# A change to a kernel

A Trainium2 kernel in raw Bass for eight cores. Each change is traced through the code before it is run; then its result is given, and at the end why.

## The inputs

From the reference program:

~~~python
kernel_name = 'mk_prb_d1_jaxref_1024_9348d3'
~~~

The reference program's inputs, by name, type and shape, before any split over the cores:

~~~text
L0_attn_h_t: float32 [8, 2048, 1024]
L0_attn_W_DQ: float32 [1024, 32]
L0_attn_b_DQ: float32 [32]
L0_attn_W_UQ: float32 [32, 1024]
L0_attn_b_UQ: float32 [1024]
L0_attn_W_DKV: float32 [1024, 32]
L0_attn_b_DKV: float32 [32]
L0_attn_W_UK: float32 [32, 1024]
L0_attn_b_UK: float32 [1024]
L0_attn_W_UV: float32 [32, 1024]
L0_attn_b_UV: float32 [1024]
L0_attn_W_QR: float32 [32, 256]
L0_attn_b_QR: float32 [256]
L0_attn_W_KR: float32 [1024, 32]
L0_attn_b_KR: float32 [32]
L0_attn_W_O: float32 [1024, 1024]
L0_attn_b_O: float32 [1024]
L0_ffn_router_w: float32 [8, 1024]
L0_ffn_router_b: float32 [8]
L0_ffn_temperature: float32 [1]
L0_ffn_wg: float32 [8, 1024, 2048]
L0_ffn_wp: float32 [8, 1024, 2048]
L0_ffn_wo: float32 [8, 2048, 1024]
~~~

## The kernel

This version passes the check below. Parts that the changes do not touch are left out, as marked.

~~~python
import math
import contextlib
import numpy as np
import ml_dtypes
import concourse.bass as bass
import concourse.mybir as mybir
F32 = mybir.dt.float32
BF16 = mybir.dt.bfloat16
F16 = mybir.dt.float16
I32 = mybir.dt.int32
AF = mybir.ActivationFunctionType
ALU = mybir.AluOpType
AX = mybir.AxisListType
D = 1024
# ... lines 15 to 22 left out
CAP = 544
# ... lines 24 to 32 left out
SEM_NAMES = (["qc", "qk", "qwo", "qc2", "xw", "xs", "yi", "wt", "wl", "sc", "as"]
             + ["x%d" % i for i in range(XSLOTS)]
             + ["al%d" % i for i in range(4)] + ["yg%d" % i for i in range(5)]
             + ["w%d" % i for i in range(NW)]
             + ["t_pre", "t_tr", "t_pj", "t_tm", "t_q", "t_s", "t_pv", "t_uz", "t_gt", "t_wp",
# ... lines 38 to 44 stand in the diff
GPOS = {"A1": 0, "A2": 1, "P1": 2, "P2": 3, "A3": 4, "P3": 5, "A4": 6}
# ... lines 46 to 52 stand in the diff
        for nm, o in GPOS.items():
            if n % GLEN == o:
                out.append((nm, n // GLEN))
    if n == A5POS:
        out.append(("A5", 0))
    if n == RKPOS:
        out.append(("RK", 0))
    if n == LSPOS:
        out.append(("LS", 0))
    return out
V_TILES = [0, 2, 4, 6, 8, 10, 12, 13, 14, 15]
def copied(i):
# ... lines 65 to 71 stand in the diff
    if e % 2 == 0 or ft not in YFT:
        return []
    i = 4 * (e // 2) + 2 * YFT.index(ft)
    return [i, i + 1]
def plan():
    where, before, last, order = {}, {}, {}, [0, 1, 2, 3]
    def use(u, allowed):
        k = [x for x in order if x in allowed][0]
        order.remove(k)
# ... lines 81 to 118 stand in the diff
    if k == "Q":
        return "v_q", i + 1
# ... lines 121 to 127 stand in the diff
        return "v_g", 10 * i + 8
    if k == "P3":
        return "s_g", 4 * i + 4
    if k == "RK":
        return "v_t", 27
    if k == "LS":
        return "v_ls", 3
    if k == "W":
# ... lines 136 to 138 left out
    if k == "X":
        return "v_x", 5 * i + use[2] + 1
    if k == "G":
        return "s_relu", 16 * i + use[2] + 1
    if k == "P":
        return "v_h", 16 * i + use[2] + 1
    return "v_ea", 5 * i + use[2] + 1
def build_nc(T):
    NT = T // 128
    NB = T // 512
    WHERE, BEFORE = plan()
# ... lines 150 to 152 left out
    dw = {}
    for nm, shp in [("wo_attn", [H * DK, D]), ("wg", [E, D, FF]), ("wp", [E, D, FF]), ("wexp", [E, FF, D]),
                    ("pw", [33, 4 * D]), ("pq", [33, H * DHR]), ("bo", [D]), ("pk", [128, KF])]:
        dw[nm] = nc.dram_tensor(nm, shp, F32, kind="ExternalInput").ap()
    dw["pb"] = nc.dram_tensor("pb", [128, 512], BF16, kind="ExternalInput").ap()
# ... lines 158 to 161 left out
    with contextlib.ExitStack() as stack:
        en = stack.enter_context
        S = {}
# ... lines 165 to 181 left out
        ]:
            S[nm] = en(nc.sbuf_tensor("s_" + nm, shp, dt)).ap()
        pb = en(nc.psum_tensor("psum8", [128, 4096], F32)).ap()
# ... lines 185 to 187 left out
        ring = S["ring"]
# ... lines 189 to 197 left out
        hT = S["moe"][:, 0:16 * CAP].rearrange("p (f t) -> p f t", f=16)
        xsb = S["moe"][:, 16 * CAP:16 * CAP + 5 * D].rearrange("p (j d) -> p j d", j=5)
        yg = [S["yg"][:, j, :] for j in range(4)]
        yg.append(S["moe"][:, 16 * CAP + 5 * D:16 * CAP + 7 * D].bitcast(F32))
        WO = ring[:, 8:10, :].rearrange("p a (c d) -> p (a c) d", d=D)
# ... lines 203 to 237 left out
        def bank(b, w=512):
            return pb[:, b * 512: b * 512 + w]
        def bankb(b, w=1024):
            return pbf[:, b * 1024: b * 1024 + w]
        def slot(k):
            return pb[:, k * 1024:(k + 1) * 1024]
        @block.sync
        def _(q):
# ... lines 246 to 249 left out
            q.dma_start(out=S["cb"], in_=dw["pb"]).then_inc(m["qc"], 16)
            q.dma_start(out=S["cf"], in_=dw["pk"][:, 0:KW]).then_inc(m["qc2"], 16)
            q.dma_start(out=wst, in_=dw["pk"][:, KW:KF].rearrange("p (k w) -> p k w", k=3)).then_inc(m["qc2"], 16)
            for i in range(2, XSLOTS):
                load_x(i)
            for i in range(NT):
                q.wait_ge(m["p_r"], i + 1)
                q.dma_start(out=dy[i * 128:(i + 1) * 128, :], in_=xin[:, i % XSLOTS, :]).then_inc(m["yi"], 16)
                q.dma_start(out=dxn[i * 128:(i + 1) * 128, :], in_=xn[:, i, :]).then_inc(m["xw"], 16)
                if i + XSLOTS < NT:
                    q.wait_ge(m["yi"], 16 * (i + 1))
                    load_x(i + XSLOTS)
            q.wait_ge(m["v_wt"], 3)
            q.dma_start(out=dwt.rearrange("(i p) e -> p i e", p=128), in_=gexv).then_inc(m["wt"], 16)
            for b in range(NB):
                q.wait_ge(m["sc"], 80 * (2 * b + 1))
                for k in range(4):
                    i = 4 * b + k
                    q.dma_start(out=yg[k], in_=dy[i * 128:(i + 1) * 128, :]).then_inc(m["al%d" % k], 16)
                for k in range(4):
                    i = 4 * b + k
                    q.wait_ge(m["v_y"], i + 1)
                    q.dma_start(out=dy[i * 128:(i + 1) * 128, :], in_=yg[k]).then_inc(m["as"], 16)
            q.wait_ge(m["yi"], 16 * NT)
# ... lines 274 to 277 left out
            with q.If(bad > 0):
# ... lines 279 to 286 left out
                for b in range(E * 4):
# ... lines 288 to 291 left out
                    for j in range(4):
                        n = 4 * b + j
                        q.wait_ge(m["r_so"], n + 1)
                        q.dma_start(out=dor2[n * 128:(n + 1) * 128, :], in_=S["yg"][:, 0, :]).then_inc(m["r_st"], 16)
# ... lines 296 to 303 left out
        def _(g):
            g.memset(warm, 0.0).then_inc(m["p_wm"], 1)
            g.dma_start(out=pre[0:33, 0:4096], in_=dw["pw"]).then_inc(m["qk"], 16)
            g.dma_start(out=S["c0"], in_=dw["bo"].rearrange("(o d) -> o d", o=1)).then_inc(m["qk"], 16)
            g.dma_start(out=S["Gt"][64:97, :, 32:64], in_=dw["pq"].rearrange("p (h c) -> p h c", h=8)).then_inc(m["qk"], 16)
            def load_w(e, i):
                w = NW * e + i
                dst = ring[:, w % NW, :]
                if i < 8:
                    hf, gp, ch = i // 4, (i % 4) // 2, i % 2
                    if e >= 1:
                        g.wait_ge(m["t_p" if gp else "t_g"], 16 * (e - 1) + 8 * hf + 8)
                    src = dw["wp" if gp else "wg"][e, :, hf * 1024:(hf + 1) * 1024]
                    g.dma_start(out=dst.rearrange("p (c f) -> p c f", c=4),
                                in_=src.rearrange("(p c) f -> p c f", c=8)[:, 4 * ch:4 * ch + 4, :]).then_inc(m["w%d" % i], 16)
                else:
                    k = i - 8
                    if e >= 1:
                        if k < 3:
                            g.wait_ge(m["t_wf"], 3 * (e - 1) + k + 1)
                        else:
                            g.wait_ge(m["t_o"], 5 * e)
                    src = dw["wexp"][e, k * 512:(k + 1) * 512, :]
                    g.dma_start(out=dst.rearrange("p (f d) -> p f d", f=4),
                                in_=src.rearrange("(f p) d -> p f d", p=128)).then_inc(m["w%d" % i], 16)
# ... lines 329 to 335 left out
                                         ).then_inc(m["xs"], 16)
            def gather_y(e):
                if e >= 1:
# ... lines 339 to 359 stand in the diff
                                     bounds_check=T - 1, oob_is_err=False).then_inc(m["sc"], 16)
            for i in range(NT):
                g.wait_ge(m["s_xn"], i + 1)
                g.tensor_scalar(xin[:, i % XSLOTS, :], xin[:, i % XSLOTS, :], S["rsd"][:, i, 1:2], S["nmr"][:, i:i + 1],
                                ALU.mult, ALU.add).then_inc(m["p_r"], 1)
# ... lines 365 to 367 left out
                if i == 12:
                    g.wait_ge(m["x3"], 32)
                    load_w(0, 0)
                    load_w(0, 1)
            g.wait_ge(m["w0"], 16)
# ... lines 373 to 382 stand in the diff
            g.tensor_tensor(oev.rearrange("p (k i) e -> p k i e", k=2),
                            S["oh"].rearrange("p k (i e) -> p k i e", e=8),
                            S["tok"].unsqueeze(1).broadcast_to([128, 2, NT, 8]), ALU.mult).then_inc(m["p_mv"], 1)
            g.wait_ge(m["p_mv"], 2)
            g.wait_ge(m["v_g"], 40)
            g.tensor_tensor(obv[:, 0:NT, :].rearrange("p j (e a) -> p j e a", a=5),
                            oev[:, 0:NT, :].unsqueeze(3).broadcast_to([128, NT, 8, 5]),
                            oa[:, 0:NT, :].unsqueeze(2).broadcast_to([128, NT, 8, 5]), ALU.mult).then_inc(m["p_mv"], 1)
# ... lines 391 to 406 stand in the diff
                if e >= 1:
                    gather_y(e)
# ... lines 409 to 416 stand in the diff
            g.wait_ge(m["v_fl"], 1)
            bad = g.value_load(S["fl"][0:1, 1:2])
            with g.If(bad > 0):
# ... lines 420 to 425 left out
                for b in range(E * 4):
                    e = b // 4
                    for k in range(4):
                        if b >= 1 or k >= 1:
                            g.wait_ge(m["r_vh"], 16 * b + 4 * k)
                        for i, nm in ((0, "wg"), (1, "wp")):
                            g.dma_start(out=rwc[:, i, :].rearrange("p (c f) -> p c f", c=8),
                                        in_=dw[nm][e, :, k * 512:(k + 1) * 512].rearrange("(p c) f -> p c f", c=8)
# ... lines 434 to 436 left out
                    for k in range(4):
                        g.dma_start(out=rwc[:, 2 + k, :].rearrange("p (f d) -> p f d", f=4),
                                    in_=dw["wexp"][e, k * 512:(k + 1) * 512, :].rearrange("(f p) d -> p f d", p=128)
                                    ).then_inc(m["r_wo"], 16)
                g.wait_ge(m["r_st"], 16 * E * 16)
                for i in range(NT):
# ... lines 443 to 449 left out
                    g.tensor_scalar(rgx[:, 0, :], rgx[:, 0, :], S["rsd"][:, i, 1:2], S["nmr"][:, i:i + 1],
                                    ALU.mult, ALU.add).then_inc(m["r_pr"], 1)
        @block.tensor
        def _(t):
# ... lines 454 to 477 left out
            def project(B):
# ... lines 479 to 485 left out
                else:
                    t.wait_ge(m["s_pj"], 2 * B)
# ... lines 488 to 492 left out
            def token_major(B):
                t.wait_ge(m["v_rt"], B + 1)
                t.wait_ge(m["s_pj"], 2 * B + 1)
# ... lines 496 to 508 left out
            for i in range(NT):
                t.wait_ge(m["s_xn"], i + 1)
# ... lines 511 to 536 left out
            def take(use):
                b = BEFORE[use]
                if b is not None:
                    sem, n = freed(b)
                    t.wait_ge(m[sem], n)
                elif WHERE[use] == 0:
                    t.wait_ge(m["v_tr"], copied(NT - 1)[0])
                    t.wait_ge(m["s_tr"], copied(NT - 1)[1])
                elif WHERE[use] == 1:
                    t.wait_ge(m["v_tm"], 2 * NB)
                elif WHERE[use] == 2:
                    t.wait_ge(m["v_pre"], 6)
                return WHERE[use]
            def q_proj(u):
                k = take(("Q", u))
                qb, gg = u // 2, u % 2
                if u == 0:
                    t.wait_ge(m["s_pj"], 2 * NB)
                for p in range(2):
                    h = 4 * gg + 2 * p
                    mm = t.matmul(pb[:, k * 1024 + p * 512:k * 1024 + (p + 1) * 512],
                                  S["Gt"][64:97, h:h + 2, :].rearrange("p h c -> p (h c)"),
                                  S["P96"][64:97, qb * 512:(qb + 1) * 512], start=True, stop=True)
                mm.then_inc(m["t_q"], 1)
            def scores(u, kt, p):
                n2 = 2 * (16 * u + kt) + p
                k = take(("S", n2))
                if kt == 0 and p == 0:
                    t.wait_ge(m["v_q"], u + 1)
                t.matmul(bank(2 * k), S["P96"][0:64, kt * 128:(kt + 1) * 128], S["qt"][0:64, u % 2, p, :],
                         start=True, stop=True)
                t.matmul(bank(2 * k + 1), S["kk2"][64:128, kt * 128:(kt + 1) * 128], S["qt"][64:128, u % 2, p, :],
                         start=True, stop=True).then_inc(m["t_s"], 1)
            def values(u, kt):
                n = 16 * u + kt
                t.wait_ge(m["s_ex"], 2 * n + 2)
                if kt == 0:
                    take(("U", u))
                    if u == 0:
                        t.wait_ge(m["v_tm"], 2 * NB)
                for b, w in ((6, S["ckt"][:, kt, :]), (7, S["onesb"][:, 0:32])):
                    for j in range(4):
                        mm = t.matmul(pb[32 * j:32 * j + 32, b * 512:(b + 1) * 512], w,
                                      S["Eb"][:, (2 * n + j // 2) % 4, (j % 2) * 512:(j % 2 + 1) * 512],
                                      start=(kt == 0), stop=(kt == 15))
                mm.then_inc(m["t_pv"], 1)
            def out_proj(i):
                k = take(("Y", i))
                t.wait_ge(m["v_un"], 2 * (i // 4) + 2)
# ... lines 586 to 592 left out
            def out_weights(i):
                k = take(("W", i))
                t.wait_ge(m["qwo"], 16)
                for dh in range(2):
                    if i < 2:
                        for h4 in range(4):
                            h = 4 * i + h4
                            mm = t.matmul(pb[32 * h4:32 * h4 + 32, (2 * k + dh) * 512:(2 * k + dh + 1) * 512],
                                          wuvT[:, h, 0:32], WO[:, h, dh * 512:(dh + 1) * 512], start=True, stop=True)
                    else:
                        for h in range(H):
                            mm = t.matmul(pb[0:1, (2 * k + dh) * 512:(2 * k + dh + 1) * 512], wuvT[:, h, 32:33],
                                          WO[:, h, dh * 512:(dh + 1) * 512], start=(h == 0), stop=(h == H - 1))
                mm.then_inc(m["t_wp"], 1)
            def gating(n2):
                for nm, it in gate_steps(n2):
# ... lines 609 to 613 left out
                    if nm == "P2":
                        k = take((nm, it))
# ... lines 616 to 619 left out
                    if nm == "P3":
                        k = take((nm, it))
# ... lines 622 to 625 left out
                    if nm == "RK":
                        k = take((nm, it))
# ... lines 628 to 635 left out
                    if nm == "LS":
                        k = take((nm, it))
# ... lines 638 to 642 left out
                                t.wait_ge(m["v_ob"], 2)
                            mm = t.matmul(pb[:, k * 1024:k * 1024 + 40], obh[:, :, j], obv[:, j, :],
                                          start=(j == 0), stop=(j == 2 * NT - 1))
# ... lines 646 to 662 stand in the diff
                    t.wait_ge(m["xs"], 5 * 16 * (e + 1))
                r = 128 if j < 4 else 32
                for c in range(8):
                    mm = t.transpose(bankb(2 * k)[:, c * 128:c * 128 + r], xsb[0:r, j, c:D:8], S["eyeb"][0:r, 0:r])
                mm.then_inc(m["t_x"], 1)
            def up(e, ft, i, nm, sem):
                k = take((nm, e, ft))
                for c in range(8):
                    wi = 4 * (ft // 8) + 2 * i + c // 4
                    if ft % 8 == 0 and c % 4 == 0:
                        t.wait_ge(m["w%d" % wi], 16 * (e + 1))
                    wt = ring[:, wi, :].rearrange("p (c f) -> p c f", c=4)
                    for th in range(2):
# ... lines 676 to 728 stand in the diff
            with t.If(bad > 0):
                for b in range(E * 4):
# ... lines 731 to 738 left out
                    for ft in range(16):
# ... lines 740 to 744 left out
                        for i, sem in ((0, "r_tg"), (1, "r_tp")):
                            wt = rwc[:, i, :].rearrange("p (c f) -> p c f", c=8)
                            for c in range(8):
                                mm = t.matmul(bank(i), wt[:, c, (ft % 4) * 128:(ft % 4 + 1) * 128], S["xT"][:, c, 0:512],
# ... lines 749 to 752 left out
                    for j in range(4):
# ... lines 754 to 756 left out
                        for f in range(16):
                            wt = rwc[:, 2 + f // 4, :].rearrange("p (f d) -> p f d", f=4)
                            for dh in range(2):
                                mm = t.matmul(bank(2 + dh), hT[:, f, j * 128:(j + 1) * 128],
                                              wt[:, f % 4, dh * 512:(dh + 1) * 512], start=(f == 0), stop=(f == 15))
# ... lines 762 to 801 left out
        def _(v):
# ... lines 803 to 825 left out
            def temperature():
# ... lines 827 to 830 left out
                v.tensor_scalar(S["rbB"], S["cf"][:, KR:KR + 8], tp[:, 2:3], None, ALU.mult).then_inc(m["v_t"], 1)
# ... lines 832 to 841 left out
            def norm(i):
                v.wait_ge(m["s_sd"], i + 1)
# ... lines 844 to 846 left out
                v.scalar_tensor_tensor(S["nmr"][:, i:i + 1], S["mv"][:, i, 0:1], -1.0, S["rsd"][:, i, 0:1],
                                       ALU.mult, ALU.mult).then_inc(m["v_nm"], 1)
# ... lines 849 to 889 left out
            def d1(it):
                v.wait_ge(m["v_g"], 10 * it)
                v.reduce_max(gs[:, :, 0:1], lav, axis=AX.X).then_inc(m["v_g"], 1)
                v.wait_ge(m["v_g"], 10 * it + 1)
                v.tensor_tensor(lav, lav, gs[:, :, 0:1].broadcast_to([128, NT, 8]), ALU.subtract).then_inc(m["v_g"], 1)
            def top2():
                n = [3]
                def after(k=None):
                    v.wait_ge(m["v_t"], n[0] if k is None else k)
# ... lines 899 to 904 left out
                v.wait_ge(m["s_g"], 13)
# ... lines 906 to 942 left out
            def ranks_of(k):
# ... lines 944 to 946 left out
                v.tensor_tensor(gexv, oh1, rk, ALU.mult).then_inc(m["v_g"], 1)
                v.tensor_tensor(lav, oh2, rk, ALU.mult).then_inc(m["v_g"], 1)
                v.tensor_copy(S["rk"], pb[:, o:o + 128]).then_inc(m["v_t"], 1)
                v.reduce_max(gs[0:1, 0, 7:8], pb[0:1, o + 512:o + 520], axis=AX.X).then_inc(m["v_t"], 1)
                r, a = S["rab"][:, 0], S["rab"][:, 1]
                v.wait_ge(m["v_g"], 32)
                v.reduce_sum(r[:, 0, :].unsqueeze(2), gexv, axis=AX.X).then_inc(m["v_g"], 1)
                v.reduce_sum(r[:, 1, :].unsqueeze(2), lav, axis=AX.X).then_inc(m["v_g"], 1)
# ... lines 955 to 958 left out
                for q in range(3):
                    v.wait_ge(m["v_g"], 35 + q)
                    v.scalar_tensor_tensor(a, r, 128.0 * (q + 2), a, ALU.is_ge, ALU.add).then_inc(m["v_g"], 1)
                v.wait_ge(m["v_g"], 38)
                rb = S["rb16"]
                v.scalar_tensor_tensor(rb.rearrange("p (k i) -> p k i", k=2), a, -128.0, r, ALU.mult, ALU.add
# ... lines 965 to 974 left out
                v.tensor_tensor(obv[:, NT:2 * NT, :].rearrange("p j (e a) -> p j e a", a=5),
                                oev[:, NT:2 * NT, :].unsqueeze(3).broadcast_to([128, NT, 8, 5]),
                                oa[:, NT:2 * NT, :].unsqueeze(2).broadcast_to([128, NT, 8, 5]), ALU.mult
                                ).then_inc(m["v_ob"], 1)
            def lists_of(k):
                o = k * 1024
                v.wait_ge(m["t_gt"], 11)
                v.tensor_scalar(S["lst"], pb[:, o:o + 40], -1.0, 0.0, ALU.add, ALU.max).then_inc(m["v_ls"], 1)
            def scatter_lists(k):
                o = k * 1024
                v.tensor_scalar(S["lz"], pb[:, o:o + 40], 0.0, float(2 * T), ALU.is_equal, ALU.mult).then_inc(m["v_ls"], 1)
                v.wait_ge(m["v_ls"], 2)
                v.scalar_tensor_tensor(S["lsts"], pb[:, o:o + 40], -1.0, S["lz"], ALU.add, ALU.add).then_inc(m["v_ls"], 1)
            def weight_rows():
                for k, (oh, dst) in enumerate(((oh1, gexv), (oh2, lav))):
                    v.tensor_tensor(dst, oh, S["w12"][:, k, :].unsqueeze(2).broadcast_to([128, NT, 8]), ALU.mult
                                    ).then_inc(m["v_wt"], 1)
                v.wait_ge(m["v_wt"], 2)
                v.tensor_tensor(gexv, gexv, lav, ALU.add).then_inc(m["v_wt"], 1)
            def evac_q(u, k):
                v.wait_ge(m["t_q"], u + 1)
                v.tensor_copy(S["qt"][:, u % 2, :, :].rearrange("p a b -> p (a b)"), slot(k)).then_inc(m["v_q"], 1)
            def finish_unit(u):
                qb, gg = u // 2, u % 2
                v.wait_ge(m["t_pv"], 16 * (u + 1))
# ... lines 1000 to 1021 stand in the diff
                v.tensor_tensor(yg[i % 4], yg[i % 4], slot(WHERE[("Y", i)]), ALU.add).then_inc(m["v_y"], 1)
            def gating(n2):
                for nm, it in gate_steps(n2):
                    if nm == "A1":
                        v.wait_ge(m["s_g"], 4 * it + 1)
                        v.reduce_sum(gs[:, :, 1:2], gexv, axis=AX.X).then_inc(m["v_g"], 1)
                    if nm == "A2":
                        v.wait_ge(m["s_g"], 4 * it + 2)
# ... lines 1030 to 1032 left out
                        v.reduce_max(cs[:, 0, :], laT, axis=AX.X).then_inc(m["v_g"], 1)
                    if nm == "P1":
                        o = WHERE[(nm, it)] * 1024
                        v.wait_ge(m["t_gt"], 3 * it + 1)
                        v.reduce_max(gs[0:8, 0, 3:4], pb[0:8, o:o + 128], axis=AX.X).then_inc(m["v_g"], 1)
                        v.wait_ge(m["v_g"], 10 * it + 6)
                        v.tensor_scalar(cs[0:8, 1, :], S["eyef"][0:8, 0:8], gs[0:8, 0, 3:4], None, ALU.mult
                                        ).then_inc(m["v_g"], 1)
                    if nm == "P2":
                        o = WHERE[(nm, it)] * 1024
# ... lines 1043 to 1045 left out
                    if nm == "A3":
                        v.wait_ge(m["s_g"], 4 * it + 3)
                        v.reduce_sum(cs[:, 2, :], gexT, axis=AX.X).then_inc(m["v_g"], 1)
                    if nm == "A4":
                        v.wait_ge(m["s_g"], 4 * it + 4)
# ... lines 1051 to 1056 left out
                    if nm == "RK":
                        ranks_of(WHERE[(nm, it)])
                    if nm == "LS":
                        lists_of(WHERE[(nm, it)])
            def weights(i):
                k = WHERE[("W", i)]
                v.wait_ge(m["t_wp"], i + 1)
                if i < 2:
                    v.tensor_copy(S["wpr"][:, i, :], slot(k)).then_inc(m["v_pre"], 1)
                else:
                    v.wait_ge(m["qk"], 3 * 16)
                    for dh in range(2):
                        v.tensor_tensor(S["c0"][:, dh * 512:(dh + 1) * 512], bank(2 * k + dh)[0:1, :],
                                        S["c0"][:, dh * 512:(dh + 1) * 512], ALU.add).then_inc(m["v_pre"], 1)
# ... lines 1071 to 1082 stand in the diff
                v.wait_ge(m["t_x"], 5 * e + j + 1)
                v.tensor_copy(S["xT"][:, :, j * 128:j * 128 + r], bankb(2 * k).rearrange("p (c t) -> p c t", c=8)[:, :, 0:r]
                              ).then_inc(m["v_x"], 1)
            def range_sums():
                v.reduce_max(cs[:, 0, 0:1], S["zst"][:, 0:8], axis=AX.X).then_inc(m["v_zf"], 1)
                v.tensor_reduce(cs[:, 0, 1:2], S["zst"][:, 8:16], axis=AX.X, op=ALU.min).then_inc(m["v_zf"], 1)
# ... lines 1089 to 1092 left out
                v.tensor_tensor(cs[:, 0, 3:4], cs[:, 0, 0:1], cs[:, 0, 2:3], ALU.add).then_inc(m["v_zf"], 1)
            def set_flag():
# ... lines 1095 to 1097 left out
                v.tensor_tensor(gs[0:1, 0, 5:6], gs[0:1, 0, 6:7], bank(6)[0:1, 0:1], ALU.add).then_inc(m["v_fl2"], 1)
                v.wait_ge(m["v_fl2"], 3)
                v.tensor_scalar(S["fl"][0:1, 1:2], gs[0:1, 0, 5:6], 1.0, None, ALU.min).then_inc(m["v_fl"], 1)
            for j in range(5):
                evac_rows(0, j)
            weight_rows()
            for e in range(E):
                for ft in range(16):
                    k = WHERE[("P", e, ft)]
                    n = 16 * e + ft
                    v.wait_ge(m["s_relu"], n + 1)
                    v.wait_ge(m["t_p"], n + 1)
                    v.tensor_tensor(hT[:, ft, :].rearrange("p (a b) -> p a b", a=2),
# ... lines 1111 to 1131 stand in the diff
            with v.If(bad > 0):
                v.wait_ge(m["sc"], 80 * E)
                v.memset(rzr, 0.0).then_inc(m["r_sl"], 1)
                v.memset(rrl, 1.0).then_inc(m["r_sl"], 1)
                v.tensor_tensor(gk, S["rk"].rearrange("p (i e) -> p i e", e=8),
                                S["ec"][:, 2:3, :].broadcast_to([128, NT, 8]), ALU.add).then_inc(m["r_sl"], 1)
                v.wait_ge(m["r_sl"], 3)
                v.tensor_tensor(gexv, oh1, gk, ALU.mult).then_inc(m["r_sl"], 1)
                v.tensor_tensor(lav, oh2, gk, ALU.mult).then_inc(m["r_sl"], 1)
                v.wait_ge(m["r_sl"], 5)
                v.reduce_sum(gs[:, :, 0:1], gexv, axis=AX.X).then_inc(m["r_sl"], 1)
                v.reduce_sum(gs[:, :, 1:2], lav, axis=AX.X).then_inc(m["r_sl"], 1)
                v.wait_ge(m["r_sl"], 7)
                v.tensor_copy(rsl.rearrange("p k i -> p i k"), gs[:, :, 0:2]).then_inc(m["r_sl"], 1)
                for b in range(E * 4):
# ... lines 1147 to 1150 left out
                    for ft in range(16):
# ... lines 1152 to 1154 left out
                        v.tensor_tensor(hT[:, ft, 0:512], S["rl"][:, 0, 0:512], bank(1), ALU.mult).then_inc(m["r_vh"], 1)
                for i in range(NT):
                    for h in range(H):
# ... lines 1158 to 1162 left out
                        v.reduce_max(rst[:, 0:1], pb[:, 0:T], axis=AX.X).then_inc(m["r_vz"], 1)
                        v.wait_ge(m["r_vz"], 2 * n + 1)
                        v.tensor_scalar(rst[:, 1:2], rst[:, 0:1], -SC, None, ALU.mult).then_inc(m["r_vm"], 1)
# ... lines 1166 to 1187 left out
                    v.tensor_tensor(xt, xt, pb[:, 4 * 512:6 * 512], ALU.add).then_inc(m["r_vy"], 1)
        @block.scalar
        def _(s):
            def sqrt(i):
# ... lines 1192 to 1194 left out
                s.activation(out=S["rsd"][:, i, 1:2], in_=S["mv"][:, i, 1:2], func=AF.Sqrt, bias=S["epsc"]
                             ).then_inc(m["s_sd"], 1)
            def evac_pj(B):
# ... lines 1198 to 1200 left out
                s.activation(out=S["P96"][0:96, B * 512:(B + 1) * 512], in_=pb[0:96, 2 * 512:3 * 512],
                             func=AF.Identity, bias=S["bcat"]).then_inc(m["s_pj"], 1)
                s.activation(out=S["kk2"][64:128, B * 512:(B + 1) * 512], in_=pb[0:64, 2 * 512:3 * 512],
                             func=AF.Identity, bias=S["bcat"][0:64, :]).then_inc(m["s_pj"], 1)
            def evac_x(i):
# ... lines 1206 to 1210 left out
                s.activation(out=xbk[B % 2][:, :, j * 128:(j + 1) * 128],
                             in_=bankb(o).rearrange("p (c t) -> p c t", c=8), func=AF.Copy).then_inc(m["s_tr"], 1)
            sqrt(0)
            for i in range(NT + 4):
                if i + 1 < NT:
                    sqrt(i + 1)
                if i < NT:
                    s.wait_ge(m["v_nm"], 2 * i + 2)
                    s.activation(out=xn[:, i, :], in_=xin[:, i % XSLOTS, :], func=AF.Identity, bias=S["nmr"][:, i:i + 1],
                                 scale=S["rsd"][:, i, 0:1]).then_inc(m["s_xn"], 1)
# ... lines 1221 to 1226 left out
            def exp(n2):
                s.wait_ge(m["t_s"], n2 + 1)
                if n2 == 0:
                    s.wait_ge(m["t_tm"], NB)
                s.activation(out=S["Eb"][:, n2 % 4, :], in_=slot(WHERE[("S", n2)]), func=AF.Exp, scale=SC
                             ).then_inc(m["s_ex"], 1)
            def gating(n2):
                for nm, it in gate_steps(n2):
                    if nm == "A1":
                        s.wait_ge(m["v_g"], 10 * it + 2)
                        s.activation(out=S["gex"], in_=S["la"], func=AF.Exp).then_inc(m["s_g"], 1)
                    if nm == "A2":
                        s.wait_ge(m["v_g"], 10 * it + 3)
                        s.activation(out=gs[:, :, 2:3].squeeze(2), in_=gs[:, :, 1:2].squeeze(2), func=AF.Ln
                                     ).then_inc(m["s_g"], 1)
                    if nm == "A3":
                        s.wait_ge(m["v_g"], 10 * it + 8)
                        s.activation(out=S["gex"], in_=S["la"], func=AF.Exp).then_inc(m["s_g"], 1)
                    if nm == "A4":
                        o = WHERE[("P3", it)] * 1024
                        s.wait_ge(m["t_gt"], 3 * it + 3)
                        s.activation(out=cs[:, 3, :], in_=pb[:, o:o + 8], func=AF.Ln).then_inc(m["s_g"], 1)
# ... lines 1249 to 1259 stand in the diff
                    s.wait_ge(m["t_g"], n + 1)
                    if n >= 2:
                        s.wait_ge(m["v_h"], n - 1)
# ... lines 1263 to 1271 stand in the diff
                s.wait_ge(m["r_sl"], 8)
                for i in range(NT):
                    s.wait_ge(m["r_x"], 16 * (i + 1))
# ... lines 1275 to 1278 left out
                for b in range(E * 4):
                    for ft in range(16):
# ... lines 1281 to 1284 left out
                        s.activation(out=S["rl"][:, 0, 0:512], in_=bank(0), func=AF.Relu).then_inc(m["r_sr"], 1)
                    for j in range(4):
# ... lines 1287 to 1290 left out
                        s.activation(out=S["yg"][:, 0, :], in_=pb[:, 2 * 512:4 * 512], func=AF.Copy).then_inc(m["r_so"], 1)
# ... lines 1292 to 1296 left out
def make_in_map(x_core, inputs):
    f32 = np.float32
    mm = {"x": np.ascontiguousarray(np.asarray(x_core, f32))}
    key = {
        "wo_attn": "L0_attn_W_O", "bo": "L0_attn_b_O",
# ... lines 1302 to 1304 left out
        mm[k] = np.ascontiguousarray(np.asarray(inputs[src], f32))
# ... lines 1306 to 1338 left out
~~~

## The check

Each version is built for the chip and then run in the instruction-level simulator with its race detector on. The run must end, and the outputs must be finite and agree with the reference within bounds. A version can fail by a data race, a semaphore race, a deadlock, NaN or inf, wrong values, a read of memory that it has not written, or a refusal by the build. The simulator fills memory that was never written with NaN and refuses most reads of bytes that still belong to an earlier tile.

## Change 1, to the kernel above

~~~diff
--- before.py
+++ after.py
@@ -38,7 +38,7 @@
                 "t_x", "t_g", "t_p", "t_o", "t_wf", "t_y",
                 "v_pre", "v_st", "v_nm", "v_tr", "v_tm", "v_q", "v_uz", "v_rz", "v_un", "v_g", "v_t",
                 "v_h", "v_x", "v_ea", "v_y", "v_wt",  "v_zf", "v_wc", "v_rt", "v_ob", "v_ls", "p_mv", "p_wm", "v_tk", "s_tr", "v_fl", "v_fl2", "t_zf",
-                "s_sd", "s_xn", "s_pj", "s_ex", "s_g", "s_relu", "p_r"]
+                "s_sd", "s_xn", "s_pj", "s_ex", "s_g", "s_relu", "s_uz", "v_e4", "p_r"]
              + ["r_z", "r_x", "r_xn", "r_sc", "r_sl", "r_xs", "r_w", "r_wo", "r_tx", "r_vx", "r_tg", "r_tp", "r_sr", "r_vh",
                 "r_to", "r_so", "r_st", "r_tq", "r_vq", "r_ts", "r_vm", "r_se", "r_te", "r_ve", "r_tu", "r_vz",
                 "r_vu", "r_tn", "r_vn", "r_ty", "r_g", "r_pr", "r_vc", "r_vy", "r_y"])
@@ -46,7 +46,7 @@
 GLEN = 7
 A5POS = 3 * GLEN
 RKPOS = A5POS + 10
-LSPOS = RKPOS + 1
+LSPOS = RKPOS + 9
 def gate_steps(n):
     out = []
     if n < 3 * GLEN:
@@ -65,7 +65,15 @@
     nv = len([x for x in V_TILES if x <= i])
     return nv, i + 1 - nv
 UNIT_OF = {_e: _e + 1 for _e in range(7)}
+K1 = 10
+JORD = (0, 4, 1, 2, 3)
+XAT = ((0,), (1, 2), (3,), (4,), ())
+WFT = (7, 8, 9)
 YFT = (5, 6)
+def key_tiles(e):
+    if e not in UNIT_OF:
+        return []
+    return list(range(K1 if e == 0 else 0, 16))
 def next_unit(e):
     return UNIT_OF.get(e + 1)
 def projected(e, ft):
@@ -81,38 +89,41 @@
         order.append(k)
         where[u], before[u], last[k] = k, last.get(k), u
     use(("Q", 0), (0, 1, 2))
-    use(("U", 0), (3,))
-    for kt in range(16):
-        for n2 in (2 * kt, 2 * kt + 1):
+    for n in range(16 + K1):
+        if n % 16 == 0:
+            use(("U", n // 16), (3,))
+        for n2 in (2 * n, 2 * n + 1):
             use(("S", n2), (0, 1, 2))
             for nm, it in gate_steps(n2):
                 if nm[0] == "P" or nm in ("RK", "LS"):
                     use((nm, it), (0, 1, 2))
-    for x in (("LS", 0), ("Q", 1)):
-        use(x, (0, 1, 2))
+        if n == 8:
+            use(("Q", 1), (0, 1, 2))
     for j in range(5):
         use(("X", 0, j), (0, 1, 2))
     for e in range(E):
         u = UNIT_OF.get(e)
-        if u is not None:
+        kts = key_tiles(e)
+        if u is not None and e >= 1:
             use(("U", u), (3,))
         for ft in range(16):
             use(("G", e, ft), (0, 1) if u is not None else (0, 1, 2))
-            if u is not None:
-                use(("S", 32 * u + 2 * ft), (2,))
+            if ft < len(kts):
+                use(("S", 32 * u + 2 * kts[ft]), (2,))
             use(("P", e, ft), (0, 1) if u is not None else (0, 1, 2))
-            if u is not None:
-                use(("S", 32 * u + 2 * ft + 1), (2,))
-            if e == 0 and ft in (1, 2, 3):
-                use(("W", ft - 1), (0, 1))
+            if ft < len(kts):
+                use(("S", 32 * u + 2 * kts[ft] + 1), (2,))
+            if e == 0 and ft in WFT:
+                use(("W", WFT.index(ft)), (0, 1))
             for i in projected(e, ft):
                 use(("Y", i), (0, 1))
-        for j in range(5):
-            use(("O", e, j), (0, 1, 2))
-            if j == 1 and next_unit(e) is not None:
+        for q in range(5):
+            use(("O", e, q), (0, 1, 2))
+            if q == 1 and next_unit(e) is not None:
                 use(("Q", next_unit(e)), (0, 1, 2))
             if e + 1 < E:
-                use(("X", e + 1, j), (0, 1, 2))
+                for j in XAT[q]:
+                    use(("X", e + 1, j), (0, 1, 2, 3) if q >= 1 else (0, 1, 2))
     return where, before
 def freed(use):
     k, i = use[0], use[1]
@@ -121,7 +132,7 @@
     if k == "S":
         return "s_ex", i + 1
     if k == "U":
-        return "v_uz", 2 * i + 2
+        return ("v_uz", 2 * i) if i >= 1 else ("s_uz", 2)
     if k == "P1":
         return "v_g", 10 * i + 6
     if k == "P2":
@@ -339,21 +350,22 @@
                     g.wait_ge(m["sc"], 80 * e)
                 if e % 2 == 1:
                     g.wait_ge(m["as"], 64 * (e // 2 + 1))
-                for j in range(5):
+                for j in JORD:
                     r = 128 if j < 4 else 32
                     off = bass.IndirectOffsetOnAxis(ap=S["lst"][0:r, 5 * e + j:5 * e + j + 1], axis=0)
                     g.indirect_dma_start(out=S["wl"][0:r, e % 2, j, :], out_offset=None, in_=dwt, in_offset=off
                                          ).then_inc(m["wl"], 16)
-                for j in range(5):
+                for j in JORD:
                     r = 128 if j < 4 else 32
                     off = bass.IndirectOffsetOnAxis(ap=S["lst"][0:r, 5 * e + j:5 * e + j + 1], axis=0)
                     g.indirect_dma_start(out=yg[j][0:r, :], out_offset=None, in_=dy, in_offset=off
                                          ).then_inc(m["yg%d" % j], 16)
-            def scatter_y(e, j):
-                if j == 0:
-                    for q in range(5):
-                        g.wait_ge(m["yg%d" % q], 16 * (e + 1))
-                g.wait_ge(m["v_ea"], 5 * e + j + 1)
+            def scatter_y(e, q):
+                if q == 0:
+                    for j in range(5):
+                        g.wait_ge(m["yg%d" % j], 16 * (e + 1))
+                g.wait_ge(m["v_ea"], 5 * e + q + 1)
+                j = JORD[q]
                 r = 128 if j < 4 else 32
                 off = bass.IndirectOffsetOnAxis(ap=S["lsts"][0:r, 5 * e + j:5 * e + j + 1], axis=0)
                 g.indirect_dma_start(out=dy, out_offset=off, in_=yg[j][0:r, :], in_offset=None,
@@ -373,10 +385,6 @@
             load_w(0, 2)
             g.wait_ge(m["w1"], 16)
             load_w(0, 3)
-            g.wait_ge(m["yi"], 16 * NT)
-            g.dma_start(out=WO, in_=dw["wo_attn"].rearrange("(c p) d -> p c d", p=128)).then_inc(m["qwo"], 16)
-            load_w(0, 4)
-            load_w(0, 5)
             g.wait_ge(m["t_pj"], NB)
             g.wait_ge(m["v_tk"], 1)
             g.wait_ge(m["v_t"], 18)
@@ -391,16 +399,20 @@
             g.wait_ge(m["xw"], NT * 16)
             g.wait_ge(m["v_ls"], 1)
             gather_x(0)
+            g.wait_ge(m["yi"], 16 * NT)
+            load_w(0, 4)
+            load_w(0, 5)
+            g.dma_start(out=WO, in_=dw["wo_attn"].rearrange("(c p) d -> p c d", p=128)).then_inc(m["qwo"], 16)
             load_w(0, 6)
             load_w(0, 7)
             load_w(0, 10)
             load_w(0, 11)
+            g.wait_ge(m["t_wp"], 3)
+            load_w(0, 8)
+            load_w(0, 9)
             g.wait_ge(m["wt"], 16)
             g.wait_ge(m["v_ls"], 3)
-            g.wait_ge(m["t_wp"], 3)
             gather_y(0)
-            load_w(0, 8)
-            load_w(0, 9)
             for e in range(E):
                 if e + 1 < E:
                     gather_x(e + 1)
@@ -409,8 +421,8 @@
                 if e + 1 < E:
                     for i in range(8):
                         load_w(e + 1, i)
-                for j in range(5):
-                    scatter_y(e, j)
+                for q in range(5):
+                    scatter_y(e, q)
                 if e + 1 < E:
                     for i in range(8, NW):
                         load_w(e + 1, i)
@@ -646,17 +658,17 @@
                         mm.then_inc(m["t_gt"], 1)
             q_proj(0)
             keep_busy(5, 7)
-            for kt in range(16):
+            for n in range(16 + K1):
                 for p in range(2):
-                    scores(0, kt, p)
-                    if kt == 0:
+                    scores(n // 16, n % 16, p)
+                    if n == 0:
                         keep_busy(3, 7)
-                    gating(2 * kt + p)
-                if kt > 0:
-                    values(0, kt - 1)
-            values(0, 15)
-            gating(LSPOS)
-            q_proj(1)
+                    gating(2 * n + p)
+                if n == 8:
+                    q_proj(1)
+                if n > 0:
+                    values((n - 1) // 16, (n - 1) % 16)
+            values(1, K1 - 1)
             def x_tile(e, j):
                 k = take(("X", e, j))
                 if j == 0:
@@ -676,53 +688,68 @@
                         mm = t.matmul(bank(2 * k + th, HC), wt[:, c % 4, (ft % 8) * 128:(ft % 8 + 1) * 128],
                                       S["xT"][:, c, th * HC:(th + 1) * HC], start=(c == 0), stop=(c == 7))
                 mm.then_inc(m[sem], 1)
-            def down(e, j):
-                k = take(("O", e, j))
-                r = 128 if j < 4 else 32
+            def down(e, q):
+                k = take(("O", e, q))
+                j = JORD[q]
                 for f in range(16):
-                    if j == 0:
+                    if q == 0:
                         if f % 4 == 0:
                             t.wait_ge(m["w%d" % (8 + f // 4)], 16 * (e + 1))
                         t.wait_ge(m["v_h"], 16 * e + f + 1)
                     wt = ring[:, 8 + f // 4, :].rearrange("p (f d) -> p f d", f=4)
                     for dh in range(2):
-                        mm = t.matmul(pb[0:r, (2 * k + dh) * 512:(2 * k + dh + 1) * 512],
-                                      hT[:, f, j * 128:j * 128 + r], wt[:, f % 4, dh * 512:(dh + 1) * 512],
+                        mm = t.matmul(pb[:, (2 * k + dh) * 512:(2 * k + dh + 1) * 512],
+                                      hT[:, f, j * 128:(j + 1) * 128], wt[:, f % 4, dh * 512:(dh + 1) * 512],
                                       start=(f == 0), stop=(f == 15))
-                    if j == 4 and f % 4 == 3 and f < 15:
+                    if q == 4 and f % 4 == 3 and f < 15:
                         mm.then_inc(m["t_wf"], 1)
+                mm.then_inc(m["t_o"], 1)
+            def down_rest(e, q):
+                k = take(("O", e, q))
+                for f4 in range(4):
+                    wt = ring[:, 8 + f4, :].rearrange("p (f d) -> p f d", f=4)
+                    for dh in range(2):
+                        for g4 in range(4):
+                            mm = t.matmul(pb[32 * g4:32 * g4 + 32, (2 * k + dh) * 512:(2 * k + dh + 1) * 512],
+                                          hT[:, 4 * f4 + g4, 512:544], wt[:, g4, dh * 512:(dh + 1) * 512],
+                                          start=(f4 == 0), stop=(f4 == 3))
                 mm.then_inc(m["t_o"], 1)
             def range_flag():
                 t.wait_ge(m["v_zf"], 3)
-                t.wait_ge(m["v_uz"], 16)
+                t.wait_ge(m["v_uz"], 14)
                 t.matmul(bank(6)[0:1, 0:1], cs[:, 0, 3:4], S["onesf"][:, 0:1], start=True, stop=True).then_inc(m["t_zf"], 1)
             for j in range(5):
                 x_tile(0, j)
             for e in range(E):
                 u = UNIT_OF.get(e)
+                kts = key_tiles(e)
                 t.wait_ge(m["v_x"], 5 * (e + 1))
                 for ft in range(16):
                     up(e, ft, 0, "G", "t_g")
-                    if u is not None:
-                        scores(u, ft, 0)
+                    if ft < len(kts):
+                        scores(u, kts[ft], 0)
                     up(e, ft, 1, "P", "t_p")
-                    if u is not None:
-                        scores(u, ft, 1)
-                        if ft > 0:
-                            values(u, ft - 1)
-                    if e == 0 and ft in (1, 2, 3):
-                        out_weights(ft - 1)
+                    if ft < len(kts):
+                        scores(u, kts[ft], 1)
+                    if 0 < ft <= len(kts):
+                        values(u, kts[ft - 1])
+                    if e == 0 and ft in WFT:
+                        out_weights(WFT.index(ft))
                     for i in projected(e, ft):
                         out_proj(i)
-                for j in range(5):
-                    down(e, j)
-                    if j == 0 and u is not None:
+                for q in range(5):
+                    if JORD[q] == 4:
+                        down_rest(e, q)
+                    else:
+                        down(e, q)
+                    if q == 0 and len(kts) == 16:
                         values(u, 15)
-                    if j == 1 and next_unit(e) is not None:
+                    if q == 1 and next_unit(e) is not None:
                         q_proj(next_unit(e))
                     if e + 1 < E:
-                        x_tile(e + 1, j)
-                    elif j == 0:
+                        for j in XAT[q]:
+                            x_tile(e + 1, j)
+                    elif q == 0:
                         range_flag()
             t.wait_ge(m["v_fl"], 1)
             bad = t.value_load(S["fl"][0:1, 1:2])
@@ -1000,22 +1027,36 @@
                 if u >= 1:
                     v.wait_ge(m["v_un"], u)
                     v.wait_ge(m["v_rz"], 2 * u)
-                v.tensor_copy(S["ucp"], bank(6)).then_inc(m["v_uz"], 1)
-                v.tensor_copy(S["zcp"], bank(7)).then_inc(m["v_uz"], 1)
-                v.wait_ge(m["v_uz"], 2 * u + 2)
+                if u >= 1:
+                    v.tensor_copy(S["ucp"], bank(6)).then_inc(m["v_uz"], 1)
+                    v.tensor_copy(S["zcp"], bank(7)).then_inc(m["v_uz"], 1)
+                    v.wait_ge(m["v_uz"], 2 * u)
+                else:
+                    v.wait_ge(m["s_uz"], 2)
                 v.reciprocal(S["rz"], S["zcp"]).then_inc(m["v_rz"], 1)
                 v.wait_ge(m["v_rz"], 2 * u + 1)
                 v.tensor_tensor(S["un"][:, gg, qb * 512:(qb + 1) * 512], S["ucp"], S["rz"], ALU.mult
                                 ).then_inc(m["v_un"], 1)
                 v.reduce_max(S["zst"][:, u:u + 1], S["zcp"], axis=AX.X)
                 v.tensor_reduce(S["zst"][:, 8 + u:9 + u], S["zcp"], axis=AX.X, op=ALU.min).then_inc(m["v_rz"], 1)
-            def add_expert(e, j):
-                r = 128 if j < 4 else 32
-                v.wait_ge(m["t_o"], 5 * e + j + 1)
+            def add_expert(e, q):
+                j = JORD[q]
+                ps = slot(WHERE[("O", e, q)])
+                v.wait_ge(m["t_o"], 5 * e + q + 1)
                 v.wait_ge(m["wl"], 80 * (e + 1))
                 v.wait_ge(m["yg%d" % j], 16 * (e + 1))
-                v.scalar_tensor_tensor(yg[j][0:r, :], slot(WHERE[("O", e, j)])[0:r, :], S["wl"][0:r, e % 2, j, e:e + 1],
-                                       yg[j][0:r, :], ALU.mult, ALU.add).then_inc(m["v_ea"], 1)
+                if j < 4:
+                    v.scalar_tensor_tensor(yg[j], ps, S["wl"][:, e % 2, j, e:e + 1], yg[j], ALU.mult, ALU.add
+                                           ).then_inc(m["v_ea"], 1)
+                else:
+                    w, yt = S["wl"][0:32, e % 2, j, e:e + 1], yg[j][0:32, :]
+                    for g4 in range(3):
+                        if g4 >= 1:
+                            v.wait_ge(m["v_e4"], 3 * e + g4)
+                        v.scalar_tensor_tensor(yt, ps[32 * g4:32 * g4 + 32, :], w, yt, ALU.mult, ALU.add
+                                               ).then_inc(m["v_e4"], 1)
+                    v.wait_ge(m["v_e4"], 3 * e + 3)
+                    v.scalar_tensor_tensor(yt, ps[96:128, :], w, yt, ALU.mult, ALU.add).then_inc(m["v_ea"], 1)
             def add_projection(i):
                 v.wait_ge(m["al%d" % (i % 4)], 16 * (i // 4 + 1))
                 v.wait_ge(m["t_y"], i + 1)
@@ -1071,12 +1112,13 @@
             evac_q(0, WHERE[("Q", 0)])
             v.wait_ge(m["v_tm"], 2 * NB)
             d1(0)
-            for n2 in range(32):
+            for n2 in range(32 + 2 * K1):
+                if n2 == 17:
+                    evac_q(1, WHERE[("Q", 1)])
                 gating(n2)
-            gating(LSPOS)
-            finish_unit(0)
-            evac_q(1, WHERE[("Q", 1)])
-            scatter_lists(WHERE[("LS", 0)])
+                if n2 == LSPOS:
+                    scatter_lists(WHERE[("LS", 0)])
+                    finish_unit(0)
             def evac_rows(e, j):
                 k = WHERE[("X", e, j)]
                 r = 128 if j < 4 else 32
@@ -1111,21 +1153,22 @@
                                     S["rl"][:, n % 2, :].rearrange("p (a b) -> p a b", a=2),
                                     slot(k).rearrange("p (a b) -> p a b", a=2)[:, :, 0:HC], ALU.mult
                                     ).then_inc(m["v_h"], 1)
-                    if e == 0 and ft in (1, 2, 3):
-                        weights(ft - 1)
+                    if e == 0 and ft in WFT:
+                        weights(WFT.index(ft))
                     for i in projected(e, ft):
                         add_projection(i)
                     if e + 1 == E and ft == 10:
                         range_sums()
-                for j in range(5):
-                    if j == 1 and next_unit(e) is not None:
+                for q in range(5):
+                    add_expert(e, q)
+                    if q == 1 and next_unit(e) is not None:
                         evac_q(next_unit(e), WHERE[("Q", next_unit(e))])
-                    add_expert(e, j)
                     if e + 1 < E:
-                        evac_rows(e + 1, j)
-                    elif j == 0:
+                        for j in XAT[q]:
+                            evac_rows(e + 1, j)
+                    elif q == 0:
                         set_flag()
-                    if j == 1 and e in UNIT_OF:
+                    if q == 1 and e in UNIT_OF:
                         finish_unit(UNIT_OF[e])
             v.wait_ge(m["v_fl"], 1)
             bad = v.value_load(S["fl"][0:1, 1:2])
@@ -1249,11 +1292,16 @@
                     if nm == "A5":
                         s.wait_ge(m["v_g"], 30)
                         s.activation(out=S["gex"], in_=S["la"], func=AF.Exp).then_inc(m["s_g"], 1)
-            for n2 in range(32):
+            for n2 in range(32 + 2 * K1):
                 exp(n2)
                 gating(n2)
+                if n2 == 33:
+                    s.wait_ge(m["t_pv"], 16)
+                    s.activation(out=S["ucp"], in_=bank(6), func=AF.Copy).then_inc(m["s_uz"], 1)
+                    s.activation(out=S["zcp"], in_=bank(7), func=AF.Copy).then_inc(m["s_uz"], 1)
             for e in range(E):
                 u = UNIT_OF.get(e)
+                kts = key_tiles(e)
                 for ft in range(16):
                     k = WHERE[("G", e, ft)]
                     n = 16 * e + ft
@@ -1263,9 +1311,9 @@
                     s.activation(out=S["rl"][:, n % 2, :].rearrange("p (a b) -> p a b", a=2),
                                  in_=slot(k).rearrange("p (a b) -> p a b", a=2)[:, :, 0:HC], func=AF.Relu
                                  ).then_inc(m["s_relu"], 1)
-                    if u is not None:
-                        exp(32 * u + 2 * ft)
-                        exp(32 * u + 2 * ft + 1)
+                    if ft < len(kts):
+                        exp(32 * u + 2 * kts[ft])
+                        exp(32 * u + 2 * kts[ft] + 1)
             s.wait_ge(m["v_fl"], 1)
             bad = s.value_load(S["fl"][0:1, 1:2])
             with s.If(bad > 0):
~~~

### Trace

1. The hunks in order.
- Semaphores: `s_uz` and `v_e4` are added to `SEM_NAMES`.
- `LSPOS` moves from 32 to 40 (RKPOS = 31).
- `K1=10`, `JORD`, `XAT`, `WFT` and `key_tiles` are new.
- `plan()`: unit 1's first 10 key tiles move into the first loop, Q1 moves to n = 8, W to ft 7, 8, 9, and X may use PSUM slot 3 (banks 6, 7) when q >= 1.
- `freed("U")` becomes `v_uz` 2i, or `s_uz` 2 for unit 0.
- gpsimd: `JORD` order in gather and scatter of y; the WO load and `load_w(0,4..9)` are reordered.
- tensor: a 26-trip attention loop, `down_rest` for the 32-row tile, x tiles placed by `XAT`, and `range_flag` waiting for 14.
- vector: `finish_unit(0)` reads copies made by scalar, `add_expert` adds four quadrants for j = 4, and the X evacuations follow `XAT`.
- scalar: 52 exps up front, and the unit 0 copies at n2 = 33.

2. First loop, positions. `gate_steps` gives RK at 31 and LS at 40, and n2 runs to 51, so both are reached. In `plan`, n = 8 gives S16, P1 (16 % 7 = 2), S17, P2 (17 % 7 = 3), Q1. The tensor code issues scores, gating, scores, gating, then `q_proj(1)`: the same order.
Does vector's `evac_q(1)` at n2 = 17, placed before `gating(17)`, block itself? With three slots cycling, S16 = a, P1 = b, S17 = c, P2 = a, Q1 = b. Q1's predecessor is P1, freed by `v_g` 26, which vector raises in `gating(16)`. P2's own evacuation is not needed by Q1. This closes.

3. Unit 0 to unit 1 in banks 6 and 7. `values(0,15)` is issued at n = 16 and brings `t_pv` to 16. `values(1,0)` at n = 17 does `take(("U",1))`, which waits `s_uz` >= 2. Scalar copies after `exp(33)`, waiting `t_pv` 16. The scores tensor needs before n = 17 (34, 35) have predecessors among exps up to 33 and later ones that need only those scores, so scalar reaches the copies. `finish_unit(0)` waits `s_uz` 2 before `S["zcp"]` is read. `finish_unit(1)` overwrites ucp after `v_un` 1 and `v_rz` 2, so the reads of unit 0 are over.

4. `Eb` has four slots. `exp(2n+4)` waits for scores n+2, which tensor issues after `values(n)`; the Trainium skill (TensorE) states that matmuls start and complete in program order. The read of `Eb` is therefore complete. In expert 0, `kts` = 10..15, scores run 52..63 at ft 0..5, and values for tiles 10..15 run at ft 1..6 through `0 < ft <= len(kts)`. `len(kts) == 16` is false, so there is no second values(1,15). `t_pv` reaches 32.

5. Weights. WO occupies ring slots 8 and 9. `load_w(0,8)` and `(0,9)` wait `t_wp` 3, raised at ft 9 of expert 0. The ups up to ft 9 need w0..w7, all issued before that wait; the downs that need w8 come later. There is no cycle. `gather_y(0)` comes after, and `add_expert(0,0)` only waits for it.

6. `down_rest`. Each group g4 writes its own quadrant, 32 partitions at 32*g4, with start at f4 = 0 and stop at f4 = 3, for f = 4*f4+g4, covering 0..15. The Trainium skill's PSUM page says groups in different quadrants of one bank are independent. Vector then adds the four quadrants, with `v_e4` waits 3e+1, 3e+2, 3e+3 between the dependent adds. Only one tensor operand is in PSUM; `w` and `yt` both start at partition 0. `t_wf` is raised in `down` at q = 4 (j = 3) at f = 3, 7, 11, still three per expert; `down_rest` at q = 1 is earlier. This is consistent.

7. Slot 3 for the x tiles. The planner picks the first slot of `order` that is allowed, and `order` has the least recently used first. Expert 0: the last use of slot 3 is `use(("U", 1), (3,))` at n = 16; for e = 0 the `e >= 1` condition skips another. From then on, Y/W/G/P/S/O/Q and X(0,j), X(1,0) all use slots 0, 1, 2, each of which is used in expert 0. So at q = 1 slot 3 stands first in `order`. After O(0,1) and Q2 comes `use(("X", 1, 1), (0, 1, 2, 3))`, which gives WHERE = 3 and BEFORE = ("U", 1).

8. What must free it? `return ("v_uz", 2 * i) if i >= 1` gives `v_uz` >= 2. The printed increments are the two copies in `finish_unit(u)` for u >= 1; unit 0 no longer raises `v_uz`. The constant 14 in `range_flag` agrees with two for each of units 1..7. So `v_uz` 2 needs `finish_unit(1)`.

9. Where does vector run `finish_unit(1)`? At e = 0, q = 1 its order is:
- `add_expert(0, 1)`: waits `t_o` 2, met by `down_rest(0,1)`.
- `evac_q(2, ...)`: waits `t_q` 3, met by `q_proj(2)`, which tensor issues before the x tiles.
- `for j in XAT[q]: evac_rows(e + 1, j)` with j = 1, 2.
- only then `if q == 1 and e in UNIT_OF: finish_unit(UNIT_OF[e])`.

`evac_rows(1, 1)` has `v.wait_ge(m["t_x"], 5 * e + j + 1)` = 7. `t_x` is 5 after expert 0's tiles and 6 after `x_tile(1, 0)` at q = 0. The seventh comes from `x_tile(1, 1)`, whose first statement is `k = take(("X", e, j))`, waiting `v_uz` >= 2.

10. Can another path break the circle? Tensor is in program order: x_tile(1,1) waits for vector. Vector is in program order: it stands at `t_x` >= 7 before `finish_unit(1)`. Neither scalar nor gpsimd raises `v_uz` or `t_x` in the printed code. Unit 1's values were all done at ft 6, so the data for `finish_unit(1)` is ready, but vector cannot reach it. The cycle holds on every schedule. The later experts have the same shape: U(u) is taken at the expert's start and slot 3 is again oldest at q = 1.

11. Remaining places, briefly. `JORD` is used alike in the gathers, scatters and adds, and `v_ea` counts by q. x tiles run in order 0..4 on both tensor and vector, so the `t_x` counts match. xT overwrites follow `add_expert(e,0)`, whose `t_o` wait is after all the ups. No earlier failure shows in these.

12. Weighing: the one fault found is certain. In expert 0, tensor waits for `v_uz` 2 before the x tile in slot 3, while vector waits for that x tile (`t_x` 7) before the `finish_unit(1)` that raises `v_uz`. No data is corrupted before this point. The forecast is a run that stops there with both engines waiting.

Verdict before the run: it deadlocks (chance of passing: 3 in 100).

### Result

The version deadlocked.

~~~text
DeadlockException: Deadlock detected!
simulate(): machine quiescent with 5 timeline(s) still parked — deadlock:
  Core 0: PE waits for DVE, DVE waits for PE.
  The program has branches, so an instruction said to be still to come may never run.
  Core 0: PE is stuck at I-3750 (EventSemaphore, just before kernel.py:678): sem_v_uz (Sem166) is 0 and must be >= 2. DVE I-31707 (TensorCopy, kernel.py:1031) would add 1, but comes 7 instructions after I-31700, where DVE is stuck; 13 more instructions would add to it.
  Core 0: DVE is stuck at I-31700 (EventSemaphore, just before kernel.py:1126): sem_t_x (Sem154) is 6 and must be >= 7. PE I-3758 (Matmult, kernel.py:678) would add 1, but comes 8 instructions after I-3750, where PE is stuck; 33 more instructions would add to it.
  Core 0: ACT is stuck at I-36298 (EventSemaphore, just before kernel.py:1311): sem_t_g (Sem155) is 16 and must be >= 17. PE I-3904 (Matmult, kernel.py:688) would add 1, but comes 154 instructions after I-3750, where PE is stuck; 111 more instructions would add to it.
  Core 0: SP is stuck at I-119 (EventSemaphore, just before kernel.py:279): sem_sc (Sem109) is 32 and must be >= 80. PL I-739 (DMACopy, kernel.py:371) would add 16, but comes 2 instructions after I-736, where PL is stuck; 37 more instructions would add to it.
  Core 0: PL is stuck at I-736 (EventSemaphore, just before kernel.py:371): sem_v_ea (Sem173) is 2 and must be >= 3. DVE I-31718 (TensorScalarPtr, kernel.py:1049) would add 1, but comes 18 instructions after I-31700, where DVE is stuck; 37 more instructions would add to it.
~~~

## Trying a fix

Steps 7 to 10 found this: PE holds at `sem_v_uz` 0 of 2, DVE at `sem_t_x` 6 of 7. A repair must run `finish_unit` before `evac_rows(e + 1, 1)` for every expert; moving that call keeps slot 3 for the x tiles.

~~~diff
--- before.py
+++ after.py
@@ -1164,4 +1164,6 @@
                     if q == 1 and next_unit(e) is not None:
                         evac_q(next_unit(e), WHERE[("Q", next_unit(e))])
+                    if q == 1 and e in UNIT_OF:
+                        finish_unit(UNIT_OF[e])
                     if e + 1 < E:
                         for j in XAT[q]:
@@ -1169,6 +1171,4 @@
                     elif q == 0:
                         set_flag()
-                    if q == 1 and e in UNIT_OF:
-                        finish_unit(UNIT_OF[e])
             v.wait_ge(m["v_fl"], 1)
             bad = v.value_load(S["fl"][0:1, 1:2])
~~~

`finish_unit(u)` needs `t_pv` 16(u+1), which tensor raises before any x tile of q = 1, so vector reaches both copies and `v_uz` gets to 2u. Tensor then issues the x tile and `t_x` moves on. No count changes. The next U waits for `X(e + 1, 4)` through `v_x`, which vector raises before the next expert. The remaining risk is a race or wrong value in later experts that the deadlock hid, for instance around `down_rest`; the counts there agree. Chance of passing: 86 in 100.

The patched version passed the check.

The run confirms that the moved call lets `v_uz` and `t_x` advance in experts 0 to 6 (the patched version was not run on a chip). The patch cures the fault; evacuations of x tiles 1 and 2 now follow the unit's reciprocal and multiply. "must run `finish_unit` before" is too strong: its two copies suffice. Allowing slot 3 from q >= 2 would also break the cycle (not tried).

## Why change 1 failed

The deciding rule shows in the message: each engine meets its waits in program order, so an engine must not wait for a tile whose slot it frees only further down. Before the change, X was allowed only `(0, 1, 2)`, so no x tile's `take` waited on `v_uz`. A chip would hang too (not run); the Trainium skill's page on debugging hangs names unsatisfiable semaphore waits as a usual cause.

The trace in hindsight. The forecast of the deadlock was right, and steps 7 to 9 decided it. The message also counts 1 + 13 = 14 increments of `v_uz` to come, which is step 8's total for units 1 to 7. The failing run got past the first loop and both down products, so the doubts in steps 2, 3 and 5 about blocked waits there are settled. The cycle that step 10 claims for later experts was not reached in the failing run; the patched version ran those experts with the new order. Step 3 misnames one predecessor: the slot that score 34 takes was last held by `RK`, not by a score, and `v_t` 27 frees it in vector's `gating(31)`; the step's conclusion stands. Steps 8 and 10 take it that no left-out line raises `v_uz` or `t_x`; the message bears this out, with 14 for `v_uz` and 6 + 1 + 33 = 40 for `t_x`, five x tiles for each of eight experts.

To carry over. When a slot planner may give a tile a slot that another use held, check that the freeing engine reaches the freeing increment before any wait of its own that depends on that tile.
